# A change to a kernel

A Trainium2 kernel in raw Bass. Each change is traced through the code before it is run; then its result is given, and at the end why.

## The inputs

From the reference program:

~~~python
kernel_name = 'mk_adaln_attn_ffn_d1_seqx_r4_c9ca4f'
~~~

The reference program's inputs, by name, type and shape:

~~~text
x: float32 [4, 512, 512]
fside_BxSxS_0: float32 [4, 512, 512]
cond_512: float32 [4, 128]
L0_cond_w: float32 [512]
L0_cond_u: float32 [512]
L0_attn_ln1_g: float32 [512]
L0_attn_ln1_b: float32 [512]
L0_attn_ln2_g: float32 [512]
L0_attn_ln2_b: float32 [512]
L0_attn_tm_w: float32 [512]
L0_attn_tm_u: float32 [512]
L0_attn_tm_mu_r: float32 [512]
L0_attn_tm_mu_k: float32 [512]
L0_attn_tm_mu_v: float32 [512]
L0_attn_tm_Wr: float32 [512, 512]
L0_attn_tm_Wk: float32 [512, 512]
L0_attn_tm_Wv: float32 [512, 512]
L0_attn_tm_Wout: float32 [512, 512]
L0_attn_cm_mu_r: float32 [512]
L0_attn_cm_mu_k: float32 [512]
L0_attn_cm_Wr: float32 [512, 512]
L0_attn_cm_Wk: float32 [512, 512]
L0_attn_cm_Wv: float32 [512, 512]
L0_cond2_w: float32 [512]
L0_cond2_u: float32 [512]
L0_ffn_gate_w: float32 [32, 512]
L0_ffn_gate_bias: float32 [32]
L0_ffn_fc1_w: float32 [256, 512]
L0_ffn_fc2_w: float32 [512, 256]
L0_ffn_w1: float32 [32, 256, 256]
L0_ffn_w2: float32 [32, 256, 256]
L0_ffn_shared_up_w: float32 [1024, 512]
L0_ffn_shared_down_w: float32 [512, 1024]
~~~

## The kernel

This version passes the check below. Parts that the changes do not touch are left out, as marked.

~~~python
import math
from contextlib import ExitStack
import concourse.bass as bass
from concourse import mybir
F32 = mybir.dt.float32
ALU = mybir.AluOpType
ACT = mybir.ActivationFunctionType
AX = mybir.AxisListType
P = 128
VECTORS = ['cond_w', 'cond2_w', 'cond_u', 'cond2_u', 'tm_u', 'ln1_g', 'ln1_b', 'ln2_g', 'ln2_b',
           'mu_r', 'mu_k', 'mu_v', 'cm_mu_r', 'cm_mu_k']
SQUARES = ['Wr', 'Wk', 'Wv', 'Wout', 'cWr', 'cWk', 'cWv']
KEY_CAP = 30.0
DEN_FLOOR = 1e-8
# ... lines 15 to 17 left out
class Steps:
    def __init__(self, eng, sem):
        self.eng, self.sem, self.base, self.n = eng, sem, 0, 0
    def did(self, instruction):
        instruction.then_inc(self.sem, 1)
        self.n += 1
    def wait(self):
        self.eng.wait_ge(self.sem, self.base + self.n)
    def rebase(self, base):
        self.base, self.n = base, 0
def build(nc, A):
    B, C, T = A['xT'].shape
    K = C // P
    E = A['gateT'].shape[1]
# ... lines 32 to 42 left out
    SLOT_BLOCKS = -(-((B * T * TOPK + E * (P - 1)) // P) // 4) * 4
    assert T == 512 and C == 512 and B == 4 and K == 4
    q2_dram = nc.dram_tensor("q2_scratch", [B, C, T], F32).ap()
    slots_in = nc.dram_tensor("slots_in", [SLOT_BLOCKS, P, LAT], F32).ap()
    slots_out = nc.dram_tensor("slots_out", [SLOT_BLOCKS, P, LAT], F32).ap()
    xs_dram = nc.dram_tensor("xs_scratch", [B, C, T], F32).ap()
    ctx = ExitStack()
    with ctx:
        limit = 212800 // 4
        arena = ctx.enter_context(nc.sbuf_tensor("arena", [P, limit], F32))
        psum = ctx.enter_context(nc.psum_tensor("banks", [P, 8, 512], F32))
        top = [0]
        def place(*dims):
            n = math.prod(dims)
            at = top[0]
            top[0] += (n + 7) // 8 * 8
            assert top[0] <= limit, (top[0], limit)
            v = arena[:, at:at + n]
            if len(dims) == 1:
                return v
            names = 'abcd'[:len(dims)]
            return v.rearrange(f"p ({' '.join(names)}) -> p {' '.join(names)}",
                               **{c: d for c, d in zip(names, dims)})
        def sem(name):
            return ctx.enter_context(nc.semaphore(name))
        ones = place(P)
        vec = place(len(VECTORS), K)
        small = place(64)
        tf = small[:, 0:4]
        out_scale = small[:, 4:8]
        decay_b = small[:, 8:12]
        eps_col = small[:, 12:13]
        tmu = small[:, 16:20]
        wexp = small[:, 24:32]
        wexp3 = wexp.rearrange("p (w k) -> p w k", w=2)
        condT = small[:, 32:36]
        decay = place(2, K, B)
        rest = place(2, K, B)
        scratch32 = place(2, K, B)
        ini = place(2, 2)
        XN = place(B, K, T)
        kept = top[0]
        W = {n: place(K, C) for n in SQUARES}
        H = place(K, T + 1)
# ... lines 87 to 93 stand in the diff
        QF = place(2, T)
        RS, TMP = (place(T) for _ in range(2))
        KV = place(2, T)
        EK, EV = (place(T) for _ in range(2))
# ... lines 98 to 103 stand in the diff
            return vec[:, VECTORS.index(name), k:k + 1]
        def bank(n):
# ... lines 106 to 112 stand in the diff
            z2_ready sq2_ready mean2_done var2_done rs2_ready norm2_ready h2_ready mix2_ready
# ... lines 114 to 120 stand in the diff
            xg_loaded0 xg_loaded1 xg_loaded2 xg_loaded3 y_stored0 y_stored1 y_stored2 y_stored3
            t1_mm xT_copied m1_mm h_relu h_ready t2_mm hT_copied m2_mm y_copied
            combined yT_mm yT_ready fc2_loaded fc2_mm out_ready out_stored0
            '''.split()}
# ... lines 125 to 139 stand in the diff
        NP = NB // 2
        top[0] = kept
        W1 = place(E, KL, INTER)
        top[0] = kept
        UPW = place(K, SH)
        DOWNW = place(KS, C)
        XS = place(B, K, T)
        assert top[0] == kept + E * KL * INTER
        region2 = top[0]
        W2 = place(E, KI, LAT)
        end2 = top[0]
        top[0] = region2
        FG = place(K, LAT + E)
        BIAS = place(E)
        SC, SB, SEL, EQ, PRE, RM, CW = (place(NT, E) for _ in range(7))
        M8 = place(NT * G, 8)
        GS, GM, OFF = (place(NT, G) for _ in range(3))
        RK, RE = (place(NT, G, G) for _ in range(2))
        LOWER = place(G, G)
        T8 = place(NT, 8)
        CNT, TOT = (place(NT) for _ in range(2))
        COL, INC = (place(E, NT) for _ in range(2))
        RM2 = place(E, NT)
        MANY = place(E, NT)
        NBK, ENDB, START = (place(E) for _ in range(3))
        EBL = place(NB, E)
        EQ3 = arena[:, top[0] - NB * E:top[0] - NB * E + NT * TOPK * E]\
            .rearrange("p (n j e) -> p n j e", n=NT, j=TOPK)
        EBF = place(NB)
        STRICT = place(P)
        JCOL = place(NT)
        ICOL = place(NB)
        assert top[0] <= end2, (top[0], end2)
        top[0] = region2
        GB = place(4, TOPK, LAT)
        FC2 = place(KL, C)
        YL = place(KL, T)
        YR = place(NT, LAT)
        YP = place(2, LAT)
        assert top[0] <= end2
        top[0] = end2
        HS = place(KS, T)
        XLR = place(NT, LAT)
        IDENT = place(P)
# ... lines 184 to 189 left out
        after = top[0]
# ... lines 191 to 196 left out
        assert top[0] <= end2 + KS * T + NT * LAT
        top[0] = after
        def ld(sp, dst, name):
            return sp.dma_start(dst, A[name].rearrange("(k p) d -> p k d", p=P))
# ... lines 201 to 205 left out
        def xg_load(sp, i, q, h):
            if not (isinstance(i, int) and i < 4):
                sp.wait_ge(S['t1_mm'], i - 3)
                sp.sem_inc(S['sp_settled'], 1)
            sp.dma_start(XGB[:, q], pair(slots_in, i)).then_inc(S[f'xg_loaded{q}'], 16)
        def y_store(sp, i, q, h):
            sp.wait_ge(S['y_copied'], i + 1)
            sp.sem_inc(S['sp_settled'], 1)
            sp.dma_start(pair(slots_out, i), YO[:, q]).then_inc(S[f'y_stored{q}'], 16)
        def part2_sp(sp):
# ... lines 216 to 222 left out
            for b in range(B):
                sp.dma_start(XS[:, b], view(xs_dram, b)).then_inc(xs_in[b], 16)
# ... lines 225 to 228 left out
            half, quarter = E // 2, E // 4
            sp.wait_ge(S['fg_mm'], NT)
            for e in range(half + quarter, E, quarter):
# ... lines 232 to 236 left out
            sp.dma_start(W1[:, half:half + quarter], w1[:, half:half + quarter]).then_inc(S['w1_loaded'], 16)
            sp.dma_start(W1[:, 0:quarter], w1[:, 0:quarter]).then_inc(S['w1_loaded'], 16)
            sp.wait_ge(S['down_mm'], K * 2)
            sp.dma_start(W1[:, quarter:half], w1[:, quarter:half]).then_inc(S['w1_loaded'], 16)
# ... lines 241 to 254 left out
            for b in range(2, B):
                sp.dma_start(XS[:, b], view(xs_dram, b)).then_inc(xs_in[b], 16)
            ld(sp, DOWNW, 'downT').then_inc(S['down_loaded'], 16)
            ld(sp, FC2, 'fc2T').then_inc(S['fc2_loaded'], 16)
            for b in range(B):
                for m in range(K):
                    sp.wait_ge(S['out_ready'], 4 * b + m + 1)
                    sp.dma_start(view(A['out'], b)[:, m, :], XN[:, b, m]).then_inc(S['out_stored0'], 16)
            sp.wait_ge(S['out_stored0'], 16 * B * K)
        def part3_pool(pool):
# ... lines 265 to 270 left out
            pool.affine_select(out=IDENT, in_=IDENT, compare_op=ALU.not_equal, fill=1.0, base=0,
                               pattern=[[-1, P]], channel_multiplier=1)
            pool.affine_select(out=STRICT, in_=STRICT, compare_op=ALU.is_gt, fill=0.0, base=0,
                               pattern=[[1, P]], channel_multiplier=-1)
            pool.iota(JCOL, pattern=[[P, NT]], base=0, channel_multiplier=0, allow_small_or_imprecise_dtypes=True)
            pool.iota(ICOL, pattern=[[1, NB]], base=0, channel_multiplier=0,
# ... lines 277 to 297 left out
        def part2_pe(pe):
# ... lines 299 to 339 left out
            def t1(i, q, h):
                pe.wait_ge(S[f'xg_loaded{q}'], 16 * h + 16)
                if not (isinstance(i, int) and i < 2):
# ... lines 343 to 348 left out
            def m1(i, q, h, e):
                pe.wait_ge(S['xT_copied'], i + 1)
                if not (isinstance(i, int) and i < 2):
# ... lines 352 to 358 left out
            def t2(i, q, h):
                pe.wait_ge(S['h_ready'], i + 1)
                if not (isinstance(i, int) and i < 2):
# ... lines 362 to 367 left out
            def m2(i, q, h, e):
                pe.wait_ge(S['hT_copied'], i + 1)
                if not (isinstance(i, int) and i < 2):
# ... lines 371 to 425 left out
        def part2_act(act, step):
# ... lines 427 to 446 left out
            def relu(i, q, h):
                act.wait_ge(S['m1_mm'], i + 1)
                if not (isinstance(i, int) and i < 2):
# ... lines 450 to 452 left out
            def hT(i, q, h):
                act.wait_ge(S['t2_mm'], i + 1)
                if not (isinstance(i, int) and i < 2):
# ... lines 456 to 458 left out
            def result(i, q, h):
                act.wait_ge(S['m2_mm'], i + 1)
                if not (isinstance(i, int) and i < 4):
# ... lines 462 to 483 left out
        def part2_dve(dve, step):
            def did(ins):
                step.did(ins)
                step.wait()
# ... lines 488 to 574 left out
            def xT(i, q, h):
                dve.wait_ge(S['t1_mm'], i + 1)
                if not (isinstance(i, int) and i < 2):
# ... lines 578 to 595 left out
            def combine(n):
                dve.wait_ge(gathered[n % 4], 16 * TOPK * (n // 4 + 1))
                for j in range(0, TOPK, 2):
# ... lines 599 to 604 left out
                    step.wait()
                dve.tensor_tensor(YR[:, n], YR[:, n], YP[:, n % 2], ALU.add)\
                   .then_inc(S['combined'], 1)
            def out(b):
                dve.wait_ge(S['yT_mm'], TT * (b + 1))
                if b:
                    dve.wait_ge(S['fc2_mm'], 4 * b)
                for k in range(KL):
                    ins = dve.tensor_copy(YL[:, k], bank(5 + k))
                ins.then_inc(S['yT_ready'], 1)
                for m in range(K):
                    dve.wait_ge(S['fc2_mm'], 4 * b + m + 1)
                    dve.wait_ge(S['down_evac'], 4 * b + m + 1)
                    dve.tensor_tensor(XN[:, b, m], XN[:, b, m], bank(7), ALU.add).then_inc(S['out_ready'], 1)
            for n in range(NT // 4 + 1):
                combine(n)
            for m in range(K):
                combine(NT // 4 + 1 + m)
                down_tile(dve, 2, m)
            out(0)
            for m in range(K):
                combine(NT // 2 + 1 + m)
                down_tile(dve, 3, m)
            out(1)
            for n in range(NT // 2 + 1 + K, NT):
                combine(n)
            for b in range(2, B):
                out(b)
        def down_tile(dve, b, m):
            n = K * b + m
            dve.wait_ge(S['down_mm'], n + 1)
            dve.tensor_tensor(XN[:, b, m], XN[:, b, m], bank(3 + n % 2), ALU.add).then_inc(S['down_evac'], 1)
        def down(dve, b):
            for m in range(K):
                down_tile(dve, b, m)
        block = ctx.enter_context(nc.Block())
        @block.sync
        def _(sp):
            sp.dma_start(vec, A['vectors'].rearrange("p (v k) -> p v k", k=K)).then_inc(S['params_loaded'], 16)
            sp.dma_start(condT, A['condT']).then_inc(S['params_loaded'], 16)
            def settle():
                sp.sem_inc(S['sp_settled'], 1)
            def load_key(it):
                par = it['par']
                if not (isinstance(it['i'], int) and it['i'] < 2):
                    sp.wait_ge(S['ev_ready'], it['i'] - 1)
# ... lines 651 to 660 stand in the diff
                settle()
                sp.dma_start(XA[:, k % 2], view(A['xT'], b)[:, k, :]).then_inc(S[f'xa_loaded{k % 2}'], 16)
            def load_final(b, m):
                first = isinstance(b, int) and b == 0 and m < 2
                if m == 0:
                    sp.wait_ge(S['q2_stored0'], 16 * (2 * b + 2))
                    sp.wait_ge(S['q2_stored1'], 16 * (2 * b + 2))
                    settle()
                if not first:
                    sp.wait_ge(S['xnew_ready'], 4 * b + max(0, m - 1))
                settle()
                sp.dma_start(XF[:, m % 2], view(A['xT'], b)[:, m, :]).then_inc(S[f'xf_loaded{m % 2}'], 16)
                if not first:
                    sp.wait_ge(S[f'xs_stored{m % 2}'], 16 * (2 * b + m // 2))
                settle()
                sp.dma_start(QF[:, m % 2], view(q2_dram, b)[:, m, :]).then_inc(S[f'qf_loaded{m % 2}'], 16)
            def store_xs(b, m):
                sp.wait_ge(S['xs_ready'], 4 * b + m + 1)
                settle()
                sp.dma_start(view(xs_dram, b)[:, m, :], QF[:, m % 2]).then_inc(S[f'xs_stored{m % 2}'], 16)
            def final(b):
                for m in range(K):
                    store_xs(b, m)
                    if m + 2 < K:
                        load_final(b, m + 2)
            def zero_slots(z):
                per = SLOT_BLOCKS // ZEROS
                if z == 0:
                    sp.wait_ge(S['zero_ready'], 1)
                sp.dma_start(slots_in[z * per:(z + 1) * per].rearrange("i p d -> p i d"),
                             ZROW.rearrange("p (o d) -> p o d", o=1).to_broadcast([P, per, LAT]))\
                  .then_inc(S[f'slots_zeroed{z % 2}'], 16)
            def iteration(b, prev, nxt, before):
                items = body_items(b) if nxt else last_items(b)
                for n, it in enumerate(items):
                    if n + 1 < len(items):
                        load_key(items[n + 1])
                    earlier = items[n - 1] if n else before
                    if earlier is not None and earlier['w'] == 1:
                        store_q2(earlier)
                    if not prev:
                        zero_slots(n)
                    if nxt and n == 2:
                        load_x(b + 1, 0)
                        load_x(b + 1, 1)
                    if nxt and n == 5:
                        load_x(b + 1, 2)
                        load_x(b + 1, 3)
                    if prev and n == (5 if nxt else 1):
                        load_final(b - 1, 0)
                        load_final(b - 1, 1)
                if nxt:
                    load_key(last_items(b + 1)[0])
                else:
                    store_q2(items[-1])
                if prev:
                    final(b - 1)
            for it in first_items[:2]:
                load_key(it)
            for n in SQUARES[:3]:
                sp.dma_start(W[n], A[n].rearrange("(k p) d -> p k d", p=P)).then_inc(w_loaded[n], 16)
            for it in first_items[2:]:
                load_key(it)
            load_key(body_items(0)[0])
            load_x(0, 0)
            load_x(0, 1)
            for n in SQUARES[3:]:
                sp.dma_start(W[n], A[n].rearrange("(k p) d -> p k d", p=P)).then_inc(w_loaded[n], 16)
            load_x(0, 2)
            load_x(0, 3)
            iteration(0, False, True, None)
            with sp.Fori(1, B - 1) as b:
                iteration(b, True, True, body_items(b - 1)[-1])
            iteration(B - 1, True, False, body_items(B - 2)[-1])
            load_final(B - 1, 0)
            load_final(B - 1, 1)
            final(B - 1)
# ... lines 738 to 786 stand in the diff
            step = Steps(act, S['act_step'])
            act.wait_ge(S['params_loaded'], 32)
            ww = vec[:, 0:2, :].rearrange("p w k -> p (w k)")
            step.did(act.activation(wexp, ww, ACT.Exp))
            step.wait()
            step.did(act.activation(wexp, wexp, ACT.Exp, scale=-1.0))
            act.wait_ge(S['cond_summed'], 1)
            act.activation(tf, bank(7)[:, 0:B], ACT.Sigmoid).then_inc(S['cond_ready'], 1)
            def pre(it):
                i, par = it['i'], it['par']
                act.wait_ge(S['keys_clipped'], i + 1)
                act.activation(EK, EK, ACT.Exp)
                act.activation(EU[:, par], EU[:, par], ACT.Exp).then_inc(S['keys_exp'], 1)
            def mid(it):
                i, par = it['i'], it['par']
                act.wait_ge(S['fwd_done'], i + 1)
                act.activation(F[:, par], F[:, par], ACT.Identity,
                               scale=rest[:, it['w'], it['k'], bass.ds(it['b'], 1)]).then_inc(S['scaled'], 1)
# ... lines 805 to 811 stand in the diff
            def slot(it, nx):
                mid(it)
                if nx is not None:
# ... lines 815 to 821 stand in the diff
                act.activation(SKt, bank(1), ACT.Sigmoid, bias=tmu[:, m:m + 1]).then_inc(S['k_evac'], 1)
            def square(which, b):
                act.wait_ge(S[f'z{which}_ready'], b + 1)
                if which == 2:
                    for q in range(2):
                        act.wait_ge(S[f'slots_zeroed{q}'], 16 * ZEROS // 2)
                dst = MR if which == 1 else NR
                act.activation(dst, H[:, :, 1:T + 1], ACT.Square).then_inc(S[f'sq{which}_ready'], 1)
            def rsqrt(which, b):
                act.wait_ge(S[f'var{which}_done'], b + 1)
                step.did(act.activation(RS, bank(6), ACT.Ln, bias=eps_col))
                step.wait()
                act.activation(RS, RS, ACT.Exp, scale=-0.5).then_inc(S[f'rs{which}_ready'], 1)
            def affine(which, b):
                act.wait_ge(S[f'norm{which}_ready'], b + 1)
                for k in range(K):
                    ins = act.activation(H[:, k, 1:T + 1], H[:, k, 1:T + 1], ACT.Identity,
                                         scale=V(f'ln{which}_g', k), bias=V(f'ln{which}_b', k))
                ins.then_inc(S[f'h{which}_ready'], 1)
            def sig_x(b):
                for k in range(K):
                    act.wait_ge(S[f'xa_loaded{k % 2}'], 16 * (2 * b + k // 2 + 1))
                    act.activation(XA[:, k % 2], XA[:, k % 2], ACT.Sigmoid).then_inc(S['sigx_ready'], 1)
            def receptance2(b, m):
                act.wait_ge(S['r2_mm'], 4 * b + m + 1)
                if m == 0:
                    act.wait_ge(S['xnew_ready'], 4 * b)
                act.activation(R2S[:, m], bank(3 + m % 2), ACT.Sigmoid).then_inc(S['r2_evac'], 1)
            def key2(b, m):
                act.wait_ge(S['k2_mm'], 4 * b + m + 1)
                if m == 0:
                    act.wait_ge(S['v2_mm'], 4 * b)
                act.activation(K2S[:, m], bank(3 + m % 2), ACT.Relu).then_inc(S['k2_evac'], 1)
                if m % 2:
                    act.wait_ge(S['k2_evac'], 4 * b + m + 1)
                    act.activation(K2S[:, m - 1:m + 1], K2S[:, m - 1:m + 1], ACT.Square).then_inc(S['k2_ready'], 1)
            def sig_new(b):
                for m in range(K):
                    act.wait_ge(S['xnew_ready'], 4 * b + m + 1)
                    if not (isinstance(b, int) and b == 0 and m == 0):
                        act.wait_ge(S['xs_ready'], 4 * b + max(0, m - 1))
                    act.activation((TMP, RS)[m % 2], XN[:, bass.ds(b, 1), m].rearrange("p o t -> p (o t)"), ACT.Sigmoid).then_inc(S['xnew_sig'], 1)
            def front(b):
# ... lines 865 to 871 left out
            def iteration(b, prev, nxt):
                items = body_items(b) if nxt else last_items(b)
                nexts = items[1:] + [last_items(b + 1)[0] if nxt else None]
                gates(b, 0)
                if prev:
                    square(2, b - 1)
                ln_exp()
                slot(items[0], nexts[0])
                gates(b, 1)
                ln_exp()
                if prev:
                    rsqrt(2, b - 1)
                    affine(2, b - 1)
                slot(items[1], nexts[1])
                gates(b, 2)
                ln_exp()
                slot(items[2], nexts[2])
                gates(b, 3)
                ln_exp()
                slot(items[3], nexts[3])
                if nxt:
                    slot(items[4], nexts[4])
                    sig_x(b + 1)
                if prev:
                    for m in range(K):
                        receptance2(b - 1, m)
                if nxt:
                    ln_exp()
                    slot(items[5], nexts[5])
                if prev:
                    for m in range(K):
                        key2(b - 1, m)
                if nxt:
# ... lines 905 to 907 left out
                    slot(items[6], nexts[6])
                    slot(items[7], nexts[7])
                if prev:
                    sig_new(b - 1)
            ln_exp()
            pre(first_items[0])
            for it, nx in zip(first_items, first_items[1:] + [last_items(0)[0]]):
                slot(it, nx)
            front(0)
            iteration(0, False, True)
            base, one = step.n, 8 + 2
            with act.Fori(1, B - 1) as b:
                step.rebase(base + one * (b - 1))
                iteration(b, True, True)
                assert step.n == one, step.n
            step.rebase(base + one * (B - 2))
            iteration(B - 1, True, False)
            square(2, B - 1)
            rsqrt(2, B - 1)
            affine(2, B - 1)
            for m in range(K):
                receptance2(B - 1, m)
            for m in range(K):
                key2(B - 1, m)
            sig_new(B - 1)
            part2_act(act, step)
        @block.vector
        def _(dve):
            step = Steps(dve, S['dve_step'])
            dve.memset(ZROW, 0.0).then_inc(S['zero_ready'], 1)
            dve.memset(H[:, :, 0:1], 0.0)
            dve.memset(eps_col, LN_EPS)
            dve.memset(ones, 1.0).then_inc(S['ones_ready'], 1)
            dve.wait_ge(S['params_loaded'], 32)
            dve.wait_ge(S['ones_ready'], 1)
            dve.tensor_scalar(tmu, vec[:, VECTORS.index('tm_u')], GATE_SHIFT, None, ALU.add)
            dve.wait_ge(S['cond_ready'], 1)
            dve.memset(ones, 1.0 / C).then_inc(S['ones_ready'], 1)
            step.did(dve.tensor_scalar(decay_b, tf, 0.5, 0.5, ALU.mult, ALU.add))
            step.did(dve.tensor_scalar(out_scale, tf, -0.2, -0.8, ALU.mult, ALU.add))
            step.wait()
            for b in range(B):
                step.did(dve.tensor_scalar(decay[:, :, :, b], wexp3, decay_b[:, b:b + 1], None, ALU.mult))
            step.wait()
            step.did(dve.tensor_scalar(scratch32, decay, -1.0, 1.0, ALU.mult, ALU.add))
            step.did(dve.tensor_scalar(rest, decay, 1.0, None, ALU.add))
            step.wait()
            step.did(dve.tensor_tensor(rest, rest, scratch32, ALU.mult))
            step.wait()
            def dcol(it):
                return decay[:, it['w'], it['k'], bass.ds(it['b'], 1)]
            def xn(b, m):
# ... lines 960 to 972 stand in the diff
                step.wait()
                dve.tensor_scalar(ini[:, par], F[:, par, :, T - 1], dcol(it), None, ALU.mult)\
                   .then_inc(S['fwd_done'], 1)
            def bwd(it):
                i, par = it['i'], it['par']
                dve.wait_ge(S['scaled'], i + 1)
                d = dcol(it).to_broadcast([P, T])
                for n in range(2):
# ... lines 981 to 1006 stand in the diff
                    dve.wait_ge(S['sigx_ready'], 4 * b + k + 1)
                    if k == 0:
                        dve.wait_ge(S['fin_done'], K if isinstance(b, int) and b == 0 else 8 * b + 1)
                    ins = dve.scalar_tensor_tensor(xn(b, k), XA[:, k % 2], out_scale[:, bass.ds(b, 1)], xn(b, k),
                                                   ALU.mult, ALU.mult)
                    ins.then_inc(S['y_tile'], 1)
            def residual(b):
                for m in range(K):
                    dve.wait_ge(S['o_mm'], 4 * b + m + 1)
                    dve.tensor_tensor(xn(b, m), xn(b, m), bank(3 + m % 2), ALU.add).then_inc(S['o_evac'], 1)
            def center(which, b):
                dve.wait_ge(S[f'mean{which}_done'], b + 1)
                mean = psum[:, 5:6, :].to_broadcast([P, K, T])
                dve.tensor_tensor(H[:, :, 1:T + 1], xn_all(b), mean, ALU.subtract).then_inc(S[f'z{which}_ready'], 1)
            def normalise(which, b):
                dve.wait_ge(S[f'rs{which}_ready'], b + 1)
                step.did(dve.scalar_tensor_tensor(TMP, bank(6), eps_col, RS, ALU.add, ALU.mult))
                step.wait()
                step.did(dve.tensor_tensor(TMP, TMP, RS, ALU.mult))
                step.wait()
                step.did(dve.tensor_scalar(TMP, TMP, -0.5, 1.5, ALU.mult, ALU.add))
                step.wait()
                step.did(dve.tensor_tensor(RS, RS, TMP, ALU.mult))
                step.wait()
                rs = RS.rearrange("p (o t) -> p o t", o=1).to_broadcast([P, K, T])
                dve.tensor_tensor(H[:, :, 1:T + 1], H[:, :, 1:T + 1], rs, ALU.mult)\
                   .then_inc(S[f'norm{which}_ready'], 1)
            def mixes(which, b):
                dve.wait_ge(S[f'h{which}_ready'], b + 1)
                names, outs = ((['mu_r', 'mu_k', 'mu_v'], [MR, MK, MV]) if which == 1 else
                               (['cm_mu_r', 'cm_mu_k'], [NR, NK]))
                diff = outs[-1]
                step.did(dve.tensor_tensor(diff, H[:, :, 1:T + 1], H[:, :, 0:T], ALU.subtract))
                step.wait()
                for name, out in zip(names, outs):
                    for k in range(K):
                        ins = dve.scalar_tensor_tensor(out[:, k], diff[:, k], V(name, k), H[:, k, 0:T],
                                                       ALU.mult, ALU.add)
                    ins.then_inc(S[f'mix{which}_ready'], 1)
            def final_a(b, m):
                dve.wait_ge(S['v2_mm'], 4 * b + m + 1)
                dve.wait_ge(S['r2_evac'], 4 * b + m + 1)
                dve.tensor_tensor(R2S[:, m], R2S[:, m], bank(3 + m % 2), ALU.mult).then_inc(S['v2_evac'], 1)
            def x_new(b, m):
                dve.wait_ge(S['v2_evac'], 4 * b + m + 1)
                step.did(dve.tensor_tensor(xn(b, m), xn(b, m), R2S[:, m], ALU.add))
                dve.wait_ge(S[f'xf_loaded{m % 2}'], 16 * (2 * b + m // 2 + 1))
                step.wait()
                dve.tensor_tensor(xn(b, m), xn(b, m), XF[:, m % 2], ALU.add).then_inc(S['xnew_ready'], 1)
            def x_side(b, m):
                dve.wait_ge(S['xnew_sig'], 4 * b + m + 1)
                dve.wait_ge(S[f'qf_loaded{m % 2}'], 16 * (2 * b + m // 2 + 1))
                dve.scalar_tensor_tensor(QF[:, m % 2], (TMP, RS)[m % 2], out_scale[:, bass.ds(b, 1)], QF[:, m % 2],
                                         ALU.mult, ALU.mult).then_inc(S['xs_ready'], 1)
            def final_b(b):
                x_new(b, 0)
                x_new(b, 1)
                x_side(b, 0)
                x_new(b, 2)
                x_side(b, 1)
# ... lines 1067 to 1078 stand in the diff
                product(b, 0)
                if prev:
                    normalise(2, b - 1)
                slot(items[1])
                product(b, 1)
                if prev:
                    mixes(2, b - 1)
                slot(items[2])
                product(b, 2)
                slot(items[3])
                product(b, 3)
                if nxt:
                    slot(items[4])
                    fin(items[4])
                    items[5]['prev'] = None
                    y_stage(b + 1)
                    slot(items[5])
                    center(1, b + 1)
                else:
                    fin(items[3])
                if prev:
                    final_a(b - 1, 0)
                    final_a(b - 1, 1)
                if nxt:
                    normalise(1, b + 1)
                if prev:
                    final_a(b - 1, 2)
                if nxt:
                    slot(items[6])
                if prev:
                    final_a(b - 1, 3)
                if nxt:
                    mixes(1, b + 1)
                    slot(items[7])
# ... lines 1113 to 1119 stand in the diff
            y_stage(0)
            center(1, 0)
# ... lines 1122 to 1128 stand in the diff
                assert step.n == one, (step.n, one)
            step.rebase(base + one * (B - 2))
            iteration(B - 1, True, False, body_items(B - 2)[-1])
            center(2, B - 1)
            normalise(2, B - 1)
            mixes(2, B - 1)
            for m in range(K):
                final_a(B - 1, m)
            final_b(B - 1)
            part2_dve(dve, step)
        @block.tensor
        def _(pe):
            def product(out, w, x, m, kt, done):
                for k in range(kt):
                    ins = pe.matmul(out, w[:, k, m * P:(m + 1) * P], x[:, k], start=(k == 0), stop=(k == kt - 1))
                ins.then_inc(done, 1)
            pe.wait_ge(S['ones_ready'], 1)
            pe.wait_ge(S['params_loaded'], 32)
            pe.matmul(bank(7)[:, 0:B], ones, condT, start=True, stop=True).then_inc(S['cond_summed'], 1)
            pe.wait_ge(S['ones_ready'], 2)
            def xn(b):
                return XN[:, bass.ds(b, 1)].rearrange("p o k t -> p (o k) t")
            def mean(which, b):
                src = xn(b)
                if which == 1:
                    pe.wait_ge(S['y_tile'], 4 * b + 4)
                else:
                    pe.wait_ge(S['o_evac'], 4 * b + 4)
                for k in range(K):
                    ins = pe.matmul(bank(5), ones, src[:, k], start=(k == 0), stop=(k == K - 1))
                ins.then_inc(S[f'mean{which}_done'], 1)
            def var(which, b):
                src = MR if which == 1 else NR
                pe.wait_ge(S[f'sq{which}_ready'], b + 1)
                for k in range(K):
                    ins = pe.matmul(bank(6), ones, src[:, k], start=(k == 0), stop=(k == K - 1))
                ins.then_inc(S[f'var{which}_done'], 1)
            def rkv(b, m):
                if m == 0:
                    pe.wait_ge(S['mix1_ready'], 3 * b + 3)
                for n, (name, src, done, evac) in enumerate((('Wr', MR, 'r_mm', 'r_evac'), ('Wk', MK, 'k_mm', 'k_evac'),
                                                             ('Wv', MV, 'v_mm', 'v_evac'))):
                    if isinstance(b, int) and b == 0 and m == 0:
                        pe.wait_ge(w_loaded[name], 16)
                    pe.wait_ge(S[evac], 4 * b + m)
                    product(bank(n), W[name], src, m, K, S[done])
            def o_proj(b):
                pe.wait_ge(S['v_evac'], 4 * b + 4)
                if isinstance(b, int) and b == 0:
                    pe.wait_ge(w_loaded['Wout'], 16)
                for m in range(K):
                    if m < 2:
                        if not (isinstance(b, int) and b == 0):
# ... lines 1182 to 1184 left out
                    product(bank(3 + m % 2), W['Wout'], PROD, m, K, S['o_mm'])
            def r2(b):
                pe.wait_ge(S['mix2_ready'], 2 * b + 2)
                if isinstance(b, int) and b == 0:
# ... lines 1189 to 1198 left out
            def v2(b, m):
# ... lines 1200 to 1203 left out
                product(bank(3 + m % 2), W['cWv'], K2S, m, K, S['v2_mm'])
            def iteration(b, prev, nxt):
                rkv(b, 0)
                if prev:
                    mean(2, b - 1)
                rkv(b, 1)
                if prev:
# ... lines 1211 to 1213 left out
                if prev:
                    r2(b - 1)
                    k2(b - 1)
                if nxt:
                    mean(1, b + 1)
                if prev:
                    v2(b - 1, 0)
                    v2(b - 1, 1)
                if nxt:
                    var(1, b + 1)
                if prev:
# ... lines 1225 to 1240 left out
def kernel(**inputs):
# ... lines 1242 to 1244 left out
    f = {n: np.asarray(v) for n, v in inputs.items()}
# ... lines 1246 to 1259 left out
    arrays = {n: np.ascontiguousarray(a) for n, a in arrays.items()}
    nc = bacc.Bacc("TRN2", target_bir_lowering=False, num_devices=1)
    aps = {n: nc.dram_tensor(n, a.shape, F32, kind="ExternalInput").ap() for n, a in arrays.items()}
# ... lines 1263 to 1267 left out
~~~

## The check

Each version is built for the chip and then run in the instruction-level simulator with its race detector on. The run must end, and the outputs must be finite and agree with the reference within bounds. A version can fail by a data race, a semaphore race, a deadlock, NaN or inf, wrong values, a read of memory that it has not written, or a refusal by the build. The simulator fills memory that was never written with NaN and refuses most reads of bytes that still belong to an earlier tile. The race detector takes semaphore waits and drains, with what follows from them, as order. Queue order serves between TensorE's matmuls and transposes, except in the row-tile case below; on another engine it does not order a compute instruction's write after an earlier compute instruction's read, whatever the distance. It also counts as data races, when nothing orders them, two engines on one PSUM bank and 32-partition quadrant, reads included; two matmuls from different row tiles of one tiling mode into one bank and quadrant; and two Pool instructions in which different Q7 cores both read or both write the same 16 partitions, the cores being counted from each operand's start partition. A wait on an engine's compute instruction covers its earlier compute instructions. Most reads of SBUF or PSUM bytes last written under another tensor's name are refused, padding included.

## Change 1, to the kernel above

~~~diff
--- before.py
+++ after.py
@@ -87,7 +87,8 @@
         MR, MK, MV = (place(K, T) for _ in range(3))
         NR, NK = (place(K, T) for _ in range(2))
         PROD = place(K, T)
-        R2S, K2S = (place(K, T) for _ in range(2))
+        R2S = place(K, T)
+        K2S = MK
         SRt, SKt = (place(T) for _ in range(2))
         XA = place(2, T)
         XF = place(2, T)
@@ -98,6 +99,7 @@
         EU, EUV = (place(2, T) for _ in range(2))
         F = place(2, 2, T)
         INV = place(T)
+        Q2 = place(2, T)
         ZROW = NR[:, 0, 0:LAT]
         ZEROS = 8
         def V(name, k):
@@ -106,7 +108,8 @@
             return psum[:, n, :]
         S = {n: sem(n) for n in '''
             params_loaded ones_ready cond_summed cond_ready coeffs_ready
-            keys_clipped keys_exp ev_ready fwd_done scaled bwd_done den_ready num_ready inv_ready fin_done
+            keys_clipped keys_exp ev_ready fwd_done scaled bwd_done den_ready num_ready inv_ready scaled_by_inv fin_done
+            gates_ready
             q2_stored0 q2_stored1 k_loaded0 k_loaded1
             xa_loaded0 xa_loaded1 sigx_ready y_ready y_tile
             z1_ready sq1_ready mean1_done var1_done rs1_ready norm1_ready h1_ready mix1_ready
@@ -114,7 +117,7 @@
             r_mm k_mm v_mm o_mm r2_mm k2_mm v2_mm
             r_evac k_evac v_evac o_evac r2_evac k2_evac k2_ready v2_evac
             xf_loaded0 xf_loaded1 qf_loaded0 qf_loaded1 xnew_ready xnew_sig xs_ready xs_stored0 xs_stored1
-            dve_step act_step pool_step sp_settled pool_settled
+            dve_step act_step sp_settled
             up_loaded down_loaded fg_loaded bias_loaded fg_mm logits_copied rows_copied sig_ready
             selected ranked routed ident_ready slots_zeroed0 slots_zeroed1 zero_ready scattered
             up_mm up_relu up_ready down_mm down_evac w1_loaded w2_loaded
@@ -125,15 +128,14 @@
         w_loaded = {n: sem("loaded_" + n) for n in SQUARES}
         xs_in = [sem(f"xs_in{b}") for b in range(B)]
         gathered = [sem(f"gathered{q}") for q in range(4)]
-        def item(i, half, b, k, w, par, stored):
-            return dict(i=i, half=half, b=b, k=k, w=w, par=par, stored=stored, prev=None)
-        first_items = [item(k, k // 2, 0, k, 0, k % 2, 0) for k in range(K)]
+        def item(i, half, b, k, w, par):
+            return dict(i=i, half=half, b=b, k=k, w=w, par=par, prev=None)
+        first_items = [item(k, k // 2, 0, k, 0, k % 2) for k in range(K)]
         ORDER = [(1, 0)] + [(0, k) for k in range(K)] + [(1, k) for k in range(1, K)]
         def body_items(b):
-            return [item(K + 8 * b + j, 2 + 4 * b + j // 2, b if w else b + 1, k, w, j % 2,
-                         2 * b + (1 if j in (2, 4, 6, 7) else 0)) for j, (w, k) in enumerate(ORDER)]
+            return [item(K + 8 * b + j, 2 + 4 * b + j // 2, b if w else b + 1, k, w, j % 2) for j, (w, k) in enumerate(ORDER)]
         def last_items(b):
-            return [item(K + 8 * b + k, 2 + 4 * b + k // 2, b, k, 1, k % 2, 2 * b + k // 2) for k in range(K)]
+            return [item(K + 8 * b + k, 2 + 4 * b + k // 2, b, k, 1, k % 2) for k in range(K)]
         def view(dram, b):
             return dram[b].rearrange("(k p) t -> p k t", p=P)
         NB = SLOT_BLOCKS
@@ -651,10 +653,10 @@
                 settle()
                 sp.dma_start(KV[:, par], view(A['fT'], it['b'])[:, it['k'], :]).then_inc(S[f'k_loaded{par}'], 16)
             def store_q2(it):
-                par = it['par']
+                ring = it['k'] % 2
                 sp.wait_ge(S['fin_done'], it['i'] + 1)
                 settle()
-                sp.dma_start(view(q2_dram, it['b'])[:, it['k'], :], F[:, par, 0]).then_inc(S[f'q2_stored{par}'], 16)
+                sp.dma_start(view(q2_dram, it['b'])[:, it['k'], :], Q2[:, ring]).then_inc(S[f'q2_stored{ring}'], 16)
             def load_x(b, k):
                 if not (isinstance(b, int) and b == 0 and k < 2):
                     sp.wait_ge(S['y_tile'], 4 * b + k - 1)
@@ -738,49 +740,40 @@
             part2_sp(sp)
         @block.gpsimd
         def _(pool):
-            step = Steps(pool, S['pool_step'])
-            pool.wait_ge(S['params_loaded'], 32)
-            def settle():
-                pool.sem_inc(S['pool_settled'], 1)
-            def pre(it):
-                i, k, w, par = it['i'], it['k'], it['w'], it['par']
-                pool.wait_ge(S[f'k_loaded{par}'], 16 * it['half'] + 16)
-                pool.wait_ge(S['fwd_done'], i)
-                settle()
-                pool.tensor_scalar(EK, KV[:, par], KEY_CAP, None, ALU.min)
-                pool.tensor_scalar(EU[:, par], KV[:, par], V('cond2_u' if w else 'cond_u', k), KEY_CAP,
-                                   ALU.add, ALU.min).then_inc(S['keys_clipped'], 1)
             def mid(it):
                 i, par = it['i'], it['par']
                 pool.wait_ge(S['keys_exp'], i + 1)
+                if not (isinstance(i, int) and i < 2):
+                    pool.wait_ge(S['num_ready'], i - 1)
                 pool.tensor_tensor(EV, EK, KV[:, par], ALU.mult)
                 pool.tensor_tensor(EUV[:, par], EU[:, par], KV[:, par], ALU.mult).then_inc(S['ev_ready'], 1)
             def post(it):
                 i, par = it['i'], it['par']
                 pool.wait_ge(S['bwd_done'], i + 1)
-                step.did(pool.tensor_tensor(F[:, par, 1], F[:, par, 1], EU[:, par], ALU.add))
-                step.wait()
-                settle()
-                pool.tensor_scalar(F[:, par, 1], F[:, par, 1], DEN_FLOOR, None, ALU.max).then_inc(S['den_ready'], 1)
                 pool.tensor_tensor(F[:, par, 0], F[:, par, 0], EUV[:, par], ALU.add).then_inc(S['num_ready'], 1)
-            def slots(items, following):
+                pool.wait_ge(S['inv_ready'], i + 1)
+                pool.tensor_tensor(F[:, par, 1], F[:, par, 1], INV, ALU.mult)
+                pool.wait_ge(S['num_ready'], i + 1)
+                pool.tensor_tensor(F[:, par, 0], F[:, par, 0], INV, ALU.mult).then_inc(S['scaled_by_inv'], 1)
+            def gate_product(b, m):
+                pool.wait_ge(S['k_evac'], 4 * b + m + 1)
+                if m == 0 and not (isinstance(b, int) and b == 0):
+                    pool.wait_ge(S['o_mm'], 4 * b)
+                pool.tensor_tensor(PROD[:, m], SRt, SKt, ALU.mult).then_inc(S['gates_ready'], 1)
+            def slots(items, following, b=None):
                 for n, it in enumerate(items):
                     nx = items[n + 1] if n + 1 < len(items) else following
                     if nx is not None:
-                        pre(nx)
                         mid(nx)
+                    if b is not None and n < K:
+                        gate_product(b, n)
                     post(it)
-            pre(first_items[0])
             mid(first_items[0])
             slots(first_items, last_items(0)[0])
-            slots(body_items(0), last_items(1)[0])
-            base = step.n
+            slots(body_items(0), last_items(1)[0], 0)
             with pool.Fori(1, B - 1) as b:
-                step.rebase(base + 8 * (b - 1))
-                slots(body_items(b), last_items(b + 1)[0])
-                assert step.n == 8
-            step.rebase(base + 8 * (B - 2))
-            slots(last_items(B - 1), None)
+                slots(body_items(b), last_items(b + 1)[0], b)
+            slots(last_items(B - 1), None, B - 1)
             part3_pool(pool)
         @block.scalar
         def _(act):
@@ -805,7 +798,7 @@
             def post(it):
                 i, par = it['i'], it['par']
                 act.wait_ge(S['den_ready'], i + 1)
-                act.wait_ge(S['fin_done'], i)
+                act.wait_ge(S['scaled_by_inv'], i)
                 step.did(act.activation(INV, F[:, par, 1], ACT.Ln))
                 step.wait()
                 act.activation(INV, INV, ACT.Exp, scale=-1.0).then_inc(S['inv_ready'], 1)
@@ -815,7 +808,7 @@
                     pre(nx)
                 post(it)
             def gates(b, m):
-                act.wait_ge(S['v_evac'], 4 * b + m)
+                act.wait_ge(S['gates_ready'], 4 * b + m)
                 act.wait_ge(S['r_mm'], 4 * b + m + 1)
                 act.activation(SRt, bank(0), ACT.Sigmoid).then_inc(S['r_evac'], 1)
                 act.wait_ge(S['k_mm'], 4 * b + m + 1)
@@ -960,13 +953,18 @@
                 return XN[:, bass.ds(b, 1), m].rearrange("p o t -> p (o t)")
             def xn_all(b):
                 return XN[:, bass.ds(b, 1)].rearrange("p o k t -> p (o k) t")
+            def clip(it):
+                k, par = it['k'], it['par']
+                dve.wait_ge(S[f'k_loaded{par}'], 16 * it['half'] + 16)
+                step.wait()
+                dve.tensor_scalar(EK, KV[:, par], KEY_CAP, None, ALU.min)
+                dve.tensor_scalar(EU[:, par], KV[:, par], V('cond2_u' if it['w'] else 'cond_u', k), KEY_CAP,
+                                  ALU.add, ALU.min).then_inc(S['keys_clipped'], 1)
             def fwd(it):
                 i, par = it['i'], it['par']
                 dve.wait_ge(S['ev_ready'], i + 1)
                 if not (isinstance(i, int) and i < 2):
                     dve.wait_ge(S['fin_done'], i - 1)
-                if not (isinstance(it['stored'], int) and it['stored'] == 0):
-                    dve.wait_ge(S[f'q2_stored{par}'], 16 * it['stored'])
                 d = dcol(it).to_broadcast([P, T])
                 dve.tensor_tensor_scan(F[:, par, 0], d, EV, 0.0, ALU.mult, ALU.add)
                 step.did(dve.tensor_tensor_scan(F[:, par, 1], d, EK, 0.0, ALU.mult, ALU.add))
@@ -981,26 +979,28 @@
                     ins = dve.tensor_tensor_scan(F[:, par, n, ::-1], d, F[:, par, n, ::-1],
                                                  ini[:, par, n:n + 1], ALU.mult, ALU.add)
                 ins.then_inc(S['bwd_done'], 1)
+                dve.wait_ge(S['bwd_done'], i + 1)
+                step.did(dve.tensor_tensor(F[:, par, 1], F[:, par, 1], EU[:, par], ALU.add))
+                step.wait()
+                dve.tensor_scalar(F[:, par, 1], F[:, par, 1], DEN_FLOOR, None, ALU.max).then_inc(S['den_ready'], 1)
             def fin(it):
-                i, par = it['i'], it['par']
-                dve.wait_ge(S['inv_ready'], i + 1)
-                step.did(dve.tensor_tensor(F[:, par, 1], F[:, par, 1], INV, ALU.mult))
-                dve.wait_ge(S['num_ready'], i + 1)
-                step.did(dve.tensor_tensor(F[:, par, 0], F[:, par, 0], INV, ALU.mult))
-                step.wait()
-                dst = F[:, par, 0] if it['w'] else xn(it['b'], it['k'])
+                i, k, par = it['i'], it['k'], it['par']
+                dve.wait_ge(S['scaled_by_inv'], i + 1)
+                if it['w'] and not (isinstance(it['b'], int) and it['b'] == 0 and k < 2):
+                    dve.wait_ge(S[f'q2_stored{k % 2}'], 16 * (2 * it['b'] + k // 2))
+                dst = Q2[:, k % 2] if it['w'] else xn(it['b'], k)
                 dve.scalar_tensor_tensor(dst, F[:, par, 1], 2.0, F[:, par, 0], ALU.subtract, ALU.mult)\
                    .then_inc(S['fin_done'], 1)
             def slot(it):
                 fwd(it)
+                if it['next'] is not None:
+                    clip(it['next'])
                 if it['prev'] is not None:
                     fin(it['prev'])
                 bwd(it)
             def product(b, m):
-                dve.wait_ge(S['k_evac'], 4 * b + m + 1)
-                step.did(dve.tensor_tensor(PROD[:, m], SRt, SKt, ALU.mult))
+                dve.wait_ge(S['gates_ready'], 4 * b + m + 1)
                 dve.wait_ge(S['v_mm'], 4 * b + m + 1)
-                step.wait()
                 dve.tensor_tensor(PROD[:, m], PROD[:, m], bank(2), ALU.mult).then_inc(S['v_evac'], 1)
             def y_stage(b):
                 for k in range(K):
@@ -1067,12 +1067,13 @@
                 x_new(b, 3)
                 x_side(b, 2)
                 x_side(b, 3)
-            def chain(items, before):
+            def chain(items, before, following):
                 for n, it in enumerate(items):
                     it['prev'] = items[n - 1] if n else before
+                    it['next'] = items[n + 1] if n + 1 < len(items) else following
                 return items
             def iteration(b, prev, nxt, before):
-                items = chain(body_items(b) if nxt else last_items(b), before)
+                items = chain(body_items(b) if nxt else last_items(b), before, last_items(b + 1)[0] if nxt else None)
                 if prev:
                     center(2, b - 1)
                 slot(items[0])
@@ -1113,7 +1114,8 @@
                 residual(b)
                 if prev:
                     final_b(b - 1)
-            chain(first_items, None)
+            chain(first_items, None, last_items(0)[0])
+            clip(first_items[0])
             for it in first_items:
                 slot(it)
             fin(first_items[-1])
@@ -1122,7 +1124,7 @@
             normalise(1, 0)
             mixes(1, 0)
             iteration(0, False, True, None)
-            base, one = step.n, 8 * 3 + K + 2 * 4 + 2 + K
+            base, one = step.n, 8 * 2 + 2 * 4 + 2 + K
             with dve.Fori(1, B - 1) as b:
                 step.rebase(base + one * (b - 1))
                 iteration(b, True, True, body_items(b - 1)[-1])
~~~

### Trace

1. Hunks in order.
- Layout: K2S becomes an alias of MK; Q2 (2×512 words) is added after INV.
- Semaphores: scaled_by_inv and gates_ready are new; pool_step and pool_settled are gone.
- Items: the field `stored` is dropped.
- SP: store_q2 reads Q2[:, k%2], with semaphore q2_stored{k%2}.
- Pool: key clipping is removed; the INV multiplies and gate_product (PROD, SRt, SKt) are added; mid gains a num_ready wait.
- ACT: post waits scaled_by_inv; gates waits gates_ready.
- DVE: clip is added, the denominator add and max move into bwd, fin is shortened, and product loses the gate multiply.
- DVE: chain sets `next`; `one` becomes 8*2+8+2+K.

2. Space. Up to XN the words are 8544; the squares take this to 22880, H to 24936, MR/MK/MV to 31080, NR/NK to 35176, PROD to 37224 and R2S to 39272. SRt, SKt, XA, XF, QF, RS, TMP, KV, EK and EV reach 46440. EU/EUV reach 48488, F 50536, INV 51048 and Q2 52072. In bytes, 208288 against 212800. It fits.

3. Is MK still being read when key2 writes it as K2S? In iteration b, ACT runs key2(b-1, m) after gates(b,3), which has `act.wait_ge(S['k_mm'], 4 * b + m + 1)` = 4b+4. Every k matmul of batch b has then read MK. For reuse by mixes(1, b+1): DVE reaches it after final_a(b-1,3), which waits v2_mm 4(b-1)+4, so v2 has read K2S. In the last iteration there is no mixes(1); key2(3) waits v2_mm 12 first. Those waits cover the alias inside part 1.

4. Does clip overwrite EK too soon? It follows `fwd(it)`, and its `step.wait()` covers the scan that read EK; fwd's ev_ready wait covers the Pool read of EK. EU[par] of item i was last used by item i-2: Pool mid by ev_ready, and DVE `F[:, par, 1] + EU` by its own step.did and wait. The Trainium skill's VectorE page says the DRAIN does not make a same-engine read-after-write safe; the new bwd code puts a bwd_done wait and a step wait between its dependent instructions.

5. Clip reads KV[:, par] after k_loaded at 16*half+16. Item 0 needs 16, item 4 (half 2) needs 48, item 12 (half 6) needs 112; the item sequence alternates parity, so the counts hold. SP reloads KV after ev_ready i-1, which follows keys_exp and keys_clipped of item i-2. Both former readers are finished.

6. Pool mid. EV for item i is written after keys_exp(i), which comes from clip(i), behind the step.wait after fwd(i-1). EUV[par] was read by post(i-2), and `pool.wait_ge(S['num_ready'], i - 1)` covers exactly that. At i=2 the value is 1; at i=0,1 the buffers are fresh. The GPSIMD page of the Trainium skill warns that consecutive Pool instructions are no barrier between cores; these are elementwise on the same partitions, and the dependent F0 update has its num_ready wait.

7. Pool post. F1 is multiplied after inv_ready, which follows ACT's read of F1, which follows den_ready. F0 waits num_ready. scaled_by_inv sits on the second multiply and covers the first. ACT rewrites INV only after scaled_by_inv ≥ i. DVE fin waits i+1, and fwd of item i+2 waits fin_done i+1 before reusing F. No PSUM operand appears on Pool: F, INV, SRt, SKt and PROD are all SBUF.

8. gate_product. SRt and SKt are read after k_evac 4b+m+1. ACT's next gates waits gates_ready 4b+m, so m=1 at b=0 waits 1. PROD is written after o_mm 4b at m=0, covering all reads by o_proj(b-1). DVE's product waits gates_ready and v_mm, then multiplies by bank(2) with one PSUM input. Bank 2 is rewritten by PE only after v_evac.

9. Can the new Pool order cycle? Body trip n=1 on Pool: mid(item2), gate(b,1), post(item1). mid(item2) needs ACT slot(item1).pre, after gates(b,1), which needs gates_ready 4b+1 and the r and k matmuls, and those need v_evac from product(b,0). product(b,0) needs gate(b,0), which Pool performs after mid(item1). DVE then does normalise(2), whose rsqrt ACT runs after gates(b,1), and slot(item1): fwd1, clip2, fin(item0). fin(item0) needs post(item0), already queued earlier on Pool, with inv_ready from ACT slot(item0). product(b,1) needs gate(b,1), available after clip2. Trips 2 and 3 repeat this. At n≥4 no gate is left. In last_items `next` is None at n=3 and mid is skipped. No cycle appears.

10. Q2 ring. fin of (b,k) with w=1 waits q2_stored{k%2} ≥ 16(2b+k//2). For b=0,k=2: 16, met by k=0's store, which SP issues at n=1. For b=1,k=0: 32, from k=2's store at n=7. For b=1,k=1: 32, from k=3's store at n=0 of the next iteration, whereas that fin is in slot 6. For b=3,k=3: 16·7=112, after k=1's store, issued at n=2 of the last iteration. Each ring has one store in flight, so the completion semaphore is never shared by overlapping DMAs. load_final's 16(2b+2) remains the total.

11. Step counts. One DVE iteration: fwd 1 and bwd 1 over eight slots = 16, normalise 4×2 = 8, mixes 2, x_new 4; sum 30 = 8*2+8+2+4. The ACT count of 10 is unchanged. clip in the first loop slot has fwd's step already counted. items[0] of each iteration was clipped by the previous slot's `next`, with the same i, b, k and half.

12. Part 2 overlays. The buffers from SRt to INV move down 2048 words, and MK is used later than before. Part 2 places HS, IDENT and the region2 tables over this arena. The dimensions INTER and SH, the start of part3_pool and the waits at the head of part2_sp are not printed, so overlaps with late readers such as v2 on MK or the store of QF cannot be settled. The printed part 2 DVE and ACT code starts only after final_b and sig_new. Remaining uses of the removed pool semaphores are likewise unseen; part3_pool takes no step argument.

13. Weighing. Every printed new access closes with a wait, and the counts agree. The riskiest is K2S over MK, closed by k_mm 4b+4 on ACT before the write and v2_mm on DVE before mixes. What remains is the unseen handover into part 2, which would show as a data race if its waits are too early. The forecast is a pass.

Verdict before the run: it passes the check (chance of passing: 77 in 100).

### Result

The version deadlocked.

~~~text
DeadlockException: Deadlock detected!
simulate(): machine quiescent with 39 timeline(s) still parked — deadlock:
  core 0 I-132: parked on SemWait { wait: SyncWait { sync_type: semaphore, id: 115, ant_name: Some("fin_done"), wait_mode: sem_ge_imm, wait_value: Some(11), wait_reg: None }, receive_overhead_ns: 0 }
  core 0 I-1919: parked on SemWait { wait: SyncWait { sync_type: semaphore, id: 105, ant_name: Some("keys_clipped"), wait_mode: sem_ge_imm, wait_value: Some(13), wait_reg: None }, receive_overhead_ns: 8 }
  core 0 I-3008: parked on SemWait { wait: SyncWait { sync_type: semaphore, id: 119, ant_name: Some("k_loaded0"), wait_mode: sem_ge_imm, wait_value: Some(112), wait_reg: None }, receive_overhead_ns: 11 }
  core 0 I-4596: parked on SemWait { wait: SyncWait { sync_type: semaphore, id: 152, ant_name: Some("o_evac"), wait_mode: sem_ge_imm, wait_value: Some(1), wait_reg: None }, receive_overhead_ns: 29 }
[cut]
~~~

## Trying a fix

SP is parked on fin_done 11: `store_q2` of item 10, `body_items(0)[6]`, at n=7. That increment is DVE's `fin` of item 10 in `slot(items[7])`, behind the `clip(it['next'])` that change 1 inserted. This clip is item 12, par 0, half 6, so it waits for k_loaded0 at 112, as the message shows; ACT's keys_clipped 13 follows. SP issues that key load by `load_key(last_items(b + 1)[0])` only after its loop, behind the same store, which closes the circle. The message is cut after PE's o_evac, a likely dependent. The repair can load the following trip's first key before n=7's store, as every other n does. Moving the load on SP keeps the early clip; the last iteration has no such key.

~~~diff
--- before.py
+++ after.py
@@ -698,4 +698,6 @@
                     if n + 1 < len(items):
                         load_key(items[n + 1])
+                    elif nxt:
+                        load_key(last_items(b + 1)[0])
                     earlier = items[n - 1] if n else before
                     if earlier is not None and earlier['w'] == 1:
@@ -712,7 +714,5 @@
                         load_final(b - 1, 0)
                         load_final(b - 1, 1)
-                if nxt:
-                    load_key(last_items(b + 1)[0])
-                else:
+                if not nxt:
                     store_q2(items[-1])
                 if prev:
~~~

For item 12 the moved load waits for ev_ready 11, which Pool reaches in `mid` of item 10, without item 10's `fin`. DVE can then clip, finish item 10 and release the store. The same holds for each b. Counts, space and the number of loads stay the same, and KV's former readers remain covered. The main risk is a second fault hidden by the deadlock, above all in the moved buffers under the part 2 overlays, whose waits are partly left out. Chance of passing: 75 in 100.

The patched version passed the check.

The run confirms the cure: the late load made the circle, and the check found no second fault behind it. The patched version was not run on a chip. The load needs only `ev_ready` 11, which `fin_done` 11 already implies, so the store gains no extra order and the early clip stays. Putting `fin` before `clip` in `slot` is another place, untried. The tie to PE's `o_evac` and the part 2 risk rested partly on left-out lines.

## Why change 1 failed

The rule comes from the code: each engine stops at its own wait, so nothing behind that wait can supply what another engine needs first. In the original kernel the clip's `k_loaded` wait stood on Pool, after `post` of items[6], so DVE could still run the fin that SP's store waits for. A chip would likely hang too (not run); the Trainium skill's page on hangs lists unsatisfiable semaphore waits as a cause.

The trace in hindsight. Step 9 asked "Can the new Pool order cycle?" and traced Pool, DVE, ACT and PE, but left SP out. Step 5 checked that clip's `k_loaded` counts add up and what lets SP reload KV, yet never asked what stands ahead of the load on SP. Step 10 placed "k=2's store at n=7" without noticing that the load of item 12 comes after that store.

Running SP's loop at n=7 would have shown it: `if n + 1 < len(items):` is false, so the store comes first and the load follows the loop. Set beside `slot`, where `clip(it['next'])` precedes `fin(it['prev'])`, the circle is complete in printed lines.

Step 9's "No cycle appears" is therefore false, and so is the forecast in step 13. Step 9 also errs, without harm, where it says that the r and k matmuls before `gates(b, 1)` need v_evac from `product(b, 0)`: in `rkv(b, 1)` they wait for `r_evac` and `k_evac`, and only the v matmul after them waits for that `v_evac`. Step 13's claim that every printed new access closes with a wait speaks only of order between accesses: the clip's `k_loaded` wait could not be met. Step 13 also looked for the remaining risk in the K2S alias and the handover into part 2, not in the moved wait. The space total and the counts in steps 2 and 11 hold. The part 2 overlay doubted in step 12 drew no report in the patched version.

To carry over. When a wait on a DMA load moves to another engine, run the issuing queue through its trips, the first and last included, and check that nothing ahead of that load waits for work the moved wait now holds back.
